# A change to a kernel

A Trainium2 kernel in Tile for eight cores. Each change is traced through the code before it is run; then its result is given, and at the end why.

## The inputs

From the reference program:

~~~python
kernel_name = 'mk_xattn_ffn_d1_seqx_r2_817f7c'
~~~

The reference program's inputs, by name, type and shape, before any split over the cores:

~~~text
x: bfloat16 [4, 1024, 512]
ctx_1024: bfloat16 [4, 1024, 512]
L0_ffn_W_r: bfloat16 [512, 512]
L0_ffn_W_k: bfloat16 [512, 512]
L0_ffn_W_v: bfloat16 [512, 512]
L0_ffn_mu_r: bfloat16 [512]
L0_ffn_mu_k: bfloat16 [512]
~~~

## The kernel

This version passes the check below.

~~~python
import numpy as np
import ml_dtypes
from contextlib import ExitStack
import concourse.bass as bass
from concourse import mybir
from concourse.libnrt import PhysicalAddress, get_dma_mask_from_physical, logical_to_physical_core_id
F32 = mybir.dt.float32
BF = mybir.dt.bfloat16
I32 = mybir.dt.int32
A = mybir.AluOpType
AF = mybir.ActivationFunctionType
BIG = 1.0e30
LANES, W, LAG = 32, 32, 2
S = (1024 + LAG * (LANES - 1)) // 2
CH = 32
NCH = (S + CH - 1) // CH
PADR = 64
RT = 5
SL = (PADR + RT * 128) * W
EPS = 1e-5
NT = NCH * CH + 1
GR = 16
TLAG = 36
NE = 644
NC = 69
def input_shard_spec():
    return {
        "x": (("core_a", "core_b"), None, None),
        "ctx_1024": (("core_a", "core_b"), None, None),
    }
def dap(t, off, dims):
    a = t[:].flatten() if len(t.shape) > 1 else t[:]
    return bass.AP(a.tensor, a.offset + off, [list(q) for q in dims])
def start_table():
    tab = np.zeros((2, NC), np.int32)
    for e in range(NC):
        if e < 32:
            f, b = (0, e), (0, 0, 31 - e)
        elif e < 64:
            f, b = (0, e - 32), (0, 0, max(30 - (e - 32), 0))
        else:
            di, db = [(1, 0), (0, 1), (2, 0), (1, 1), (0, 2)][e - 64]
            f, b = (di, 31), (1, db, 31)
        tab[0, e] = (S - 1 - f[0]) * 1024 + f[1]
        loc = 31 - b[0]
        tab[1, e] = (S - 1 - b[1] - LAG * loc) * 1024 + b[2] + W * loc
    return tab
def kernel(tc, ins, outs):
    nc = tc.nc
    x, ctx = ins["x"], ins["ctx_1024"]
    wr, wk, wv = ins["L0_ffn_W_r"], ins["L0_ffn_W_k"], ins["L0_ffn_W_v"]
    mur, muk = ins["L0_ffn_mu_r"], ins["L0_ffn_mu_k"]
    out = outs[0]
    DVE = nc.vector
    eye = np.eye(128, dtype=np.float32)
    tab_perm = nc.inline_tensor(np.stack([eye, eye[:, ::-1]]).astype(ml_dtypes.bfloat16), name="tab_perm")
    tab_jf = nc.inline_tensor(np.ascontiguousarray(eye[:, ::-1]), name="tab_jf")
    tab_dir = nc.inline_tensor(np.stack([np.zeros((128, 1)), np.ones((128, 1))]).astype(np.float32), name="tab_dir")
    tab_col = nc.inline_tensor(np.broadcast_to(np.arange(513, dtype=np.float32), (128, 513)).copy(), name="tab_col")
    tab_row = nc.inline_tensor((639.0 - 2048.0 - np.arange(NE, dtype=np.float32)).reshape(1, NE), name="tab_row")
    tab_pos = nc.inline_tensor(np.broadcast_to(1.0 + 4.0 * np.arange(NT, dtype=np.float32), (LANES, NT)).copy(), name="tab_pos")
    tab_start = nc.inline_tensor(start_table(), name="tab_start")
    edge = np.zeros((LANES, 1), np.float32)
    edge[LANES - 1] = BIG
    tab_edge = nc.inline_tensor(edge, name="tab_edge")
    pid = nc.partition_id()
    d = pid % 2
    with ExitStack() as st:
        cp = st.enter_context(tc.sbuf_pool(name="const", bufs=1))
        dp = st.enter_context(tc.tile_pool(name="dram", bufs=1, space=bass.MemoryType.DRAM))
        ps = st.enter_context(tc.psum_pool(name="ps", bufs=2))
        pst = st.enter_context(tc.psum_pool(name="pst", bufs=2))
        wp = st.enter_context(tc.sbuf_pool(name="work", bufs=2))
        dst = ExitStack()
        dpp = dst.enter_context(tc.sbuf_pool(name="dpp", bufs=1))
        epst = cp.tile([128, 1], F32, name="epst")
        nc.vector.memset(epst[:], EPS)
        perm = cp.tile([128, 128], BF, name="perm")
        dirv = cp.tile([128, 1], F32, name="dirv")
        nc.gpsimd.dma_start(out=perm[:], in_=tab_perm[bass.ds(d, 1), :, :].rearrange("o p f -> (o p) f"))
        Dd = dp.tile([LANES, SL], F32, name="Dd")
        pads = dpp.tile([LANES, GR, W], F32, name="pads", tag="E21")
        nc.vector.memset(pads[:], BIG)
        for q in range(PADR * W // 512):
            nc.gpsimd.dma_start(out=dap(Dd, q * 512, [[SL, LANES], [1, 512]]), in_=pads[:].rearrange("p a b -> p (a b)"))
        xTh = dpp.tile([128, 4, 1024], BF, name="xTh")
        xTl = dpp.tile([128, 4, 1024], BF, name="xTl")
        cT = dpp.tile([128, 4, RT * 128], BF, name="cT")
        augx = dpp.tile([6, 1024], BF, name="augx")
        augc = dpp.tile([6, RT * 128], BF, name="augc")
        pos = dpp.tile([LANES, NT], F32, name="pos")
        nc.gpsimd.dma_start(out=pos[:], in_=tab_pos[:, :])
        def split3(src, cols, c0):
            h = wp.tile([128, 1], F32, name="sp_h")
            nc.gpsimd.tensor_copy(cols[:, c0:c0 + 1], src)
            nc.gpsimd.tensor_tensor(out=h[:], in0=src, in1=cols[:, c0:c0 + 1], op=A.subtract)
            nc.gpsimd.tensor_copy(cols[:, c0 + 1:c0 + 2], h[:])
            nc.gpsimd.tensor_tensor(out=cols[:, c0 + 2:c0 + 3], in0=h[:], in1=cols[:, c0 + 1:c0 + 2], op=A.subtract)
        def trans(dst_, src, pm):
            p = pst.tile([128, 512], BF, name="tp")
            for k in range(4):
                nc.tensor.transpose(p[:, k * 128:(k + 1) * 128], src[:, k * 128:(k + 1) * 128], pm[:])
            nc.scalar.copy(dst_, p[:].rearrange("p (k f) -> p k f", k=4))
        def tr_aug(dst_, cols, pm):
            p = pst.tile([128, 512], BF, name="tpa")
            nc.tensor.transpose(p[0:6, 0:128], cols[:, 0:6], pm[:])
            nc.scalar.copy(dst_, p[0:6, 0:128])
        def halfneg(src):
            hv = wp.tile([128, 1], F32, name="hv")
            nc.gpsimd.tensor_scalar(out=hv[:], in0=src, scalar1=-0.5, scalar2=None, op0=A.mult)
            return hv
        def ctile(t, q=None):
            ct = wp.tile([128, 512], BF, name="ct")
            off = t * 128 + d * (896 - 256 * t)
            (q or nc.sync).dma_start(out=ct[:], in_=ctx[0, bass.ds(off, 128), :])
            sq = wp.tile([128, 512], BF, name="junk")
            aa = wp.tile([128, 1], F32, name="caa")
            nc.scalar.activation(sq[:], ct[:], AF.Square, accum_out=aa[:])
            ha = halfneg(aa[:])
            cols = wp.tile([128, 6], BF, name="ccols")
            nc.gpsimd.memset(cols[:], 1.0)
            split3(ha[:], cols, 3)
            trans(cT[:, :, t * 128:(t + 1) * 128], ct, perm)
            tr_aug(augc[:, t * 128:(t + 1) * 128], cols, perm)
        def ln_stats(src, sfx, np_=128):
            bs = wp.tile([128, 6], F32, name="bs" + sfx)
            nc.vector.bn_stats(bs[0:np_, :], src)
            mv = wp.tile([128, 2], F32, name="mv" + sfx)
            nc.vector.bn_aggr(mv[0:np_, :], bs[0:np_, :])
            rs = wp.tile([128, 1], F32, name="rs" + sfx)
            nc.scalar.activation(rs[0:np_, :], mv[0:np_, 1:2], AF.Sqrt, bias=epst[0:np_, :])
            nc.vector.reciprocal(rs[0:np_, :], rs[0:np_, :])
            return mv, rs
        xin = [dpp.tile([128, 4, 512], BF, name=f"xin{i}", tag=f"wn{i}") for i in range(2)]
        xcols = dpp.tile([128, 8, 6], BF, name="xcols")
        nc.gpsimd.memset(xcols[:], 1.0)
        xmv = dpp.tile([128, 8, 2], F32, name="xmv")
        xrs = dpp.tile([128, 8], F32, name="xrs")
        keepx = {}
        def xload(t, q):
            off = t * 128 + d * (896 - 256 * t)
            q.dma_start(out=xin[t // 4][:, t % 4, :], in_=x[0, bass.ds(off, 128), :])
        sp = dpp.tile([128, 9, 3], BF, name="sp")
        caa = dpp.tile([128, 1], F32, name="caa0")
        def xA(t):
            bs = wp.tile([128, 6], F32, name="bsx")
            nc.vector.bn_stats(bs[:], xin[t // 4][:, t % 4, :])
            nc.vector.bn_aggr(xmv[:, t, :], bs[:])
        def xR(b):
            nc.scalar.activation(xrs[:, b:b + 4], xmv[:, b:b + 4, 1], AF.Sqrt, bias=epst[:])
            nc.vector.reciprocal(xrs[:, b:b + 4], xrs[:, b:b + 4])
        scr = dpp.tile([128, NT * 33], F32, name="scr", tag="Tb")
        def xB(t):
            xn = scr[:, t * 512:(t + 1) * 512]
            nc.vector.tensor_scalar(out=xn, in0=xin[t // 4][:, t % 4, :], scalar1=xmv[:, t, 0:1], scalar2=xrs[:, t:t + 1], op0=A.subtract, op1=A.mult)
            xh = wp.tile([128, 512], BF, name="xh")
            nc.scalar.copy(xh[:], xn)
            xl = wp.tile([128, 512], BF, name="xl")
            nc.gpsimd.tensor_tensor(out=xl[:], in0=xn, in1=xh[:], op=A.subtract)
            keepx[t] = (xh, xl)
        def xH(t):
            trans(xTh[:, :, t * 128:(t + 1) * 128], keepx[t][0], perm)
        def xL(t):
            p = pst.tile([128, 512], BF, name="tp")
            for k in range(4):
                nc.tensor.transpose(p[:, k * 128:(k + 1) * 128], keepx[t][1][:, k * 128:(k + 1) * 128], perm[:])
            o = xTl[:, :, t * 128:(t + 1) * 128]
            i = p[:].rearrange("p (k f) -> p k f", k=4)
            if t < 4:
                nc.vector.tensor_copy(o, i)
            else:
                nc.scalar.copy(o, i)
        def xsplit(b, eng, withc):
            n = 5 if withc else 4
            hb = dpp.tile([128, 5], F32, name=f"hb{b}")
            h1 = dpp.tile([128, 5], F32, name=f"hc{b}")
            if withc:
                eng.tensor_scalar(out=hb[:, 4:5], in0=caa[:], scalar1=-0.5, scalar2=None, op0=A.mult)
            eng.tensor_tensor(out=hb[:, 0:4], in0=xmv[:, b:b + 4, 1], in1=xrs[:, b:b + 4], op=A.mult)
            yield
            eng.tensor_tensor(out=hb[:, 0:4], in0=hb[:, 0:4], in1=xrs[:, b:b + 4], op=A.mult)
            yield
            eng.tensor_scalar(out=hb[:, 0:4], in0=hb[:, 0:4], scalar1=-256.0, scalar2=None, op0=A.mult)
            yield
            v = sp[:, b:b + n, :] if b == 0 else sp[:, 5:9, :]
            eng.tensor_copy(v[:, :, 0], hb[:, 0:n])
            yield
            eng.tensor_tensor(out=h1[:, 0:n], in0=hb[:, 0:n], in1=v[:, :, 0], op=A.subtract)
            yield
            eng.tensor_copy(v[:, :, 1], h1[:, 0:n])
            yield
            eng.tensor_tensor(out=v[:, :, 2], in0=h1[:, 0:n], in1=v[:, :, 1], op=A.subtract)
            yield
            eng.tensor_copy(xcols[:, b:b + 4, 0:3], v[:, 0:4, :])
            if withc:
                eng.tensor_copy(ccol[:, 3:6], sp[:, 4, :])
            p = pst.tile([128, 512], BF, name="tpa")
            for q in range(4):
                nc.tensor.transpose(p[0:6, q * 128:(q + 1) * 128], xcols[:, b + q, :], perm[:])
            nc.scalar.copy(augx[:, b * 128:(b + 4) * 128], p[0:6, :])
            if withc:
                tr_aug(augc[:, 0:128], ccol, perm)
        ccol = dpp.tile([128, 6], BF, name="ccol")
        nc.gpsimd.memset(ccol[:], 1.0)
        def ctile0():
            ct = wp.tile([128, 512], BF, name="ct")
            off = d * 896
            nc.scalar.dma_start(out=ct[:], in_=ctx[0, bass.ds(off, 128), :])
            return ct
        def ctile0b(ct):
            sq = wp.tile([128, 512], BF, name="junk")
            nc.scalar.activation(sq[:], ct[:], AF.Square, accum_out=caa[:])
            trans(cT[:, :, 0:128], ct, perm)
        def dtile(r, c0, ncol):
            p = ps.tile([128, 512], F32, name="pd")
            rr = slice(r * 128, (r + 1) * 128)
            cc = slice(c0, c0 + ncol)
            for k in range(4):
                nc.tensor.matmul(p[:, 0:ncol], cT[:, k, rr], xTh[:, k, cc], start=(k == 0), stop=False)
                nc.tensor.matmul(p[:, 0:ncol], cT[:, k, rr], xTl[:, k, cc], start=False, stop=False)
            nc.tensor.matmul(p[:, 0:ncol], augc[:, rr], augx[:, cc], start=False, stop=True)
            d2 = wp.tile([128, 512], F32, name="d2")
            nc.scalar.activation(d2[:, 0:ncol], p[:, 0:ncol], AF.Relu, scale=-2.0)
            nc.scalar.activation(d2[:, 0:ncol], d2[:, 0:ncol], AF.Sqrt)
            nc.sync.dma_start(
                out=dap(Dd, (c0 // W) * SL + (PADR + r * 128) * W, [[W, 128], [SL, ncol // W], [1, W]]),
                in_=d2[:, 0:ncol].rearrange("p (l c) -> p l c", c=W))
        P33 = 33
        Dt = [dpp.tile([LANES, CH, P33], F32, name=f"Dt{i}") for i in range(2)]
        for t_ in Dt:
            nc.gpsimd.memset(t_[:, :, 0:1], 0.0)
            nc.gpsimd.memset(t_[0:1, :, 0:1], BIG)
        Rt = [dpp.tile([LANES, CH, P33], F32, name=f"Rt{i}") for i in range(2)]
        Mt = [dpp.tile([LANES, CH, P33], F32, name=f"Mt{i}") for i in range(2)]
        nc.gpsimd.memset(Mt[0][:, 0:2, 0:1], BIG)
        Rm = dpp.tile([LANES, P33], F32, name="Rm")
        nc.gpsimd.memset(Rm[:], BIG)
        nc.gpsimd.memset(Rm[0:1, 0:1], 0.0)
        E1 = [dpp.tile([LANES, GR, W], F32, name=f"E1{i}") for i in range(2)]
        E2 = [dpp.tile([LANES, GR, W], F32, name=f"E2{i}") for i in range(2)]
        Bt = [dpp.tile([LANES, GR, W], F32, name=f"Bt{i}") for i in range(3)]
        tiny = cp.tile([LANES, 1], F32, name="tiny")
        nc.gpsimd.memset(tiny[:], 1.0e-35)
        ka1 = cp.tile([LANES, 1], F32, name="ka1")
        nc.gpsimd.memset(ka1[:], -2047.5)
        khf = cp.tile([LANES, 1], F32, name="khf")
        nc.gpsimd.memset(khf[:], 0.5)
        def loadD(k, s0=0, n=CH):
            nc.sync.dma_start(
                out=Dt[k % 2][:, s0:s0 + n, 1:33],
                in_=dap(Dd, (k * CH + s0 + PADR) * W, [[SL - LAG * W, LANES], [W, n], [1, W]]))
        def Rrow(t, a, b):
            if t < 0:
                return Rm[:, a:b]
            return Rt[(t // CH) % 2][:, t % CH, a:b]
        def Mrow(t, a, b):
            return Mt[(t // CH) % 2][:, t % CH, a:b]
        def xD(q):
            dtile(0, q * 128, 128)
            loadD(0, q * 8, 8)
        mask = [31] + list(range(31))
        where = {}
        bend = []
        nt = [0]
        groups = [(q, GR) for q in range(0, 512, GR)] + [(q, 8) for q in range(512, 528, 8)]
        ng = [0]
        def bulk(t0, n):
            g = ng[0]
            ng[0] += 1
            if t0 >= 496 and not bend:
                bend.append(dpp.tile([LANES, 64, W], F32, name="bend", tag="xTh"))
            b = bend[0][:, t0 - 496:t0 - 496 + n, :] if t0 >= 496 else Bt[g % 3][:, 0:n, :]
            for q in range(n):
                where[t0 + q] = b[:, q, :]
            k, o = t0 // CH, t0 % CH
            e1, e2 = E1[g % 2], E2[g % 2]
            R, M = Rt[k % 2], Mt[k % 2]
            a = 0
            if o == 0:
                nc.gpsimd.tensor_tensor(out=e1[:, 0, :], in0=Rrow(t0 - 1, 1, 33), in1=Rrow(t0 - 1, 0, 32), op=A.subtract)
                a = 1
            nc.gpsimd.tensor_tensor(out=e1[:, a:n, :], in0=R[:, o - 1 + a:o - 1 + n, 1:33], in1=R[:, o - 1 + a:o - 1 + n, 0:32], op=A.subtract)
            nc.gpsimd.tensor_tensor(out=e2[:, 0:n, :], in0=R[:, o:o + n, 0:32], in1=M[:, o:o + n, 1:33], op=A.subtract)
            nc.scalar.activation(e1[:, 0:n, :], e1[:, 0:n, :], AF.Sign, bias=tiny[:])
            nc.scalar.activation(e1[:, 0:n, :], e1[:, 0:n, :], AF.Identity, scale=-2048.5, bias=ka1[:])
            nc.scalar.activation(e2[:, 0:n, :], e2[:, 0:n, :], AF.Sign, bias=tiny[:])
            nc.scalar.activation(e2[:, 0:n, :], e2[:, 0:n, :], AF.Identity, scale=0.5, bias=khf[:])
            nc.gpsimd.tensor_tensor(out=e2[:, 0:n, :], in0=e2[:, 0:n, :], in1=e1[:, 0:n, :], op=A.mult)
            pa = pos[:, t0 + 1:t0 + 1 + n]
            pb = bass.AP(pa.tensor, pa.offset, [list(q) for q in pa.ap] + [[0, W]])
            nc.gpsimd.tensor_tensor(out=b, in0=e2[:, 0:n, :], in1=pb, op=A.add)
        def bulk_dve(t0, n, et, h):
            k, o = t0 // CH, t0 % CH
            e1, e2 = et[:, h:h + 8, :], et[:, h + 32:h + 40, :]
            R, M = Rt[k % 2], Mt[k % 2]
            b = bend[0][:, t0 - 496:t0 - 496 + n, :]
            for q in range(n):
                where[t0 + q] = b[:, q, :]
            V = nc.vector
            V.tensor_tensor(out=e1[:, 0:n, :], in0=R[:, o - 1:o - 1 + n, 0:32], in1=R[:, o - 1:o - 1 + n, 1:33], op=A.is_le)
            yield
            V.tensor_tensor(out=e2[:, 0:n, :], in0=M[:, o:o + n, 1:33], in1=R[:, o:o + n, 0:32], op=A.is_le)
            yield
            V.tensor_scalar(out=e1[:, 0:n, :], in0=e1[:, 0:n, :], scalar1=-4097.0, scalar2=1.0, op0=A.mult, op1=A.add)
            yield
            V.tensor_tensor(out=e2[:, 0:n, :], in0=e2[:, 0:n, :], in1=e1[:, 0:n, :], op=A.mult)
            yield
            pa = pos[:, t0 + 1:t0 + 1 + n]
            pb = bass.AP(pa.tensor, pa.offset, [list(q) for q in pa.ap] + [[0, W]])
            V.tensor_tensor(out=b, in0=e2[:, 0:n, :], in1=pb, op=A.add)
            yield
        def tmax(t):
            nc.vector.tensor_tensor(out=Tb[:, t + 1, 1:33], in0=Tb[:, t, 0:32], in1=where[t], op=A.max)
        wt, mix = {}, {}
        def wprep(nm, w_, m_):
            wn = dpp.tile([128, 4, 512], BF, name="wn", tag="wn1" if nm == "r" else "wn0")
            nc.sync.dma_start(out=wn[:], in_=w_[:, :].rearrange("(n p) c -> p n c", p=128))
            w1 = cp.tile([128, 4, 512], BF, name="w1" + nm)
            if m_ is not None:
                mb_ = cp.tile([128, 4], BF, name="mub" + nm)
                nc.sync.dma_start(out=mb_[:], in_=m_[:].rearrange("(k p) -> p k", p=128))
                mf = cp.tile([128, 4], F32, name="muf" + nm)
                nc.gpsimd.tensor_copy(mf[:], mb_[:])
                mn = cp.tile([128, 4], F32, name="mun" + nm)
                nc.gpsimd.tensor_scalar(out=mn[:], in0=mf[:], scalar1=-1.0, scalar2=1.0, op0=A.mult, op1=A.add)
                mix[nm] = (mf, mn)
            if nm == "k":
                wt["ka"] = wa = cp.tile([128, 4, 512], BF, name="wka")
                wt["kb"] = wb = cp.tile([128, 4, 512], BF, name="wkb")
            for k in range(4):
                p = pst.tile([128, 512], BF, name="tp")
                for n in range(4):
                    nc.tensor.transpose(p[:, n * 128:(n + 1) * 128], wn[:, n, k * 128:(k + 1) * 128], ident[:])
                nc.scalar.copy(w1[:, k, :], p[:])
                if nm == "k":
                    nc.scalar.activation(wa[:, k, :], p[:], AF.Identity, scale=mf[:, k:k + 1])
                    nc.scalar.activation(wb[:, k, :], p[:], AF.Identity, scale=mn[:, k:k + 1])
            wt[nm] = w1
        with tc.manual_schedule(engines={e_.engine for e_ in (nc.vector, nc.sync, nc.scalar, nc.gpsimd, nc.tensor)}):
            dum = cp.tile([128, 1], F32, name="dum")
            nc.scalar.activation(dum[:], epst[:], AF.Sqrt)
            ct0 = ctile0()
            for q in range(8):
                xload(q, nc.sync)
            for q in range(4):
                xA(q)
            ctile0b(ct0)
            xR(0)
            g = xsplit(0, nc.vector, True)
            next(g)
            xB(0)
            next(g)
            next(g)
            next(g)
            xB(1)
            next(g)
            next(g)
            next(g)
            xH(0)
            next(g, None)
            xB(2)
            xL(0)
            xH(1)
            dtile(0, 0, 128)
            xB(3)
            xL(1)
            xH(2)
            dtile(0, 128, 128)
            loadD(0, 0, 8)
            xA(4)
            xL(2)
            xH(3)
            dtile(0, 256, 128)
            loadD(0, 8, 8)
            xA(5)
            xL(3)
            xA(6)
            xA(7)
            dtile(0, 384, 128)
            loadD(0, 16, 8)
            xR(4)
            loadD(0, 24, 8)
            g = xsplit(4, nc.vector, False)
            for t in range(4, 8):
                next(g)
                if t > 5:
                    xH(t - 2)
                    xL(t - 2)
                xB(t)
                if t > 5:
                    next(g)
            next(g)
            next(g, None)
            for t in range(4, 8):
                if t > 5:
                    xH(t)
                    xL(t)
                dtile(0, t * 128, 128)
                if t > 4:
                    loadD(1, (t - 5) * 8, 8)
            loadD(1, 24, 8)
            Tb = dpp.tile([LANES, NT, P33], I32, name="Tb", tag="Tb")
            nc.gpsimd.tensor_scalar(out=Tb[:, :, 0], in0=pos[:], scalar1=-1.0, scalar2=None, op0=A.add)
            nc.gpsimd.memset(Tb[:, 0, 1:33], 0)
            ev = cp.tile([1, NE], I32, name="ev")
            nc.gpsimd.memset(ev[:], 0)
            tot = cp.tile([LANES, NC], F32, name="tot")
            nc.gpsimd.memset(tot[:], -3.0e38)
            mx = cp.tile([LANES, 32], F32, name="mx")
            nc.gpsimd.memset(mx[:], 0.0)
            me = cp.tile([LANES, 32], F32, name="me")
            nc.gpsimd.memset(me[:], 0.0)
        with tc.manual_schedule(engines={nc.vector.engine, nc.sync.engine}):
            for t in range(S):
                k = t // CH
                if t % CH == 4 and k >= 1 and k + 1 < NCH:
                    loadD(k + 1)
                    if k % 4 == 1 and k // 4 + 1 < RT:
                        r = k // 4 + 1
                        ctile(r)
                        dtile(r, 0, 512)
                        if r < 4:
                            dtile(r, 512, 512)
                if t == 64:
                    ident = cp.tile([128, 128], BF, name="ident")
                    nc.sync.dma_start(out=ident[:], in_=tab_perm[0, :, :])
                    jf = cp.tile([128, 128], F32, name="jf")
                    nc.sync.dma_start(out=jf[:], in_=tab_jf[:, :])
                    nc.sync.dma_start(out=dirv[:], in_=tab_dir[bass.ds(d, 1), :, :].rearrange("o p f -> (o p) f"))
                    edg = cp.tile([LANES, 1], F32, name="edg")
                    nc.sync.dma_start(out=edg[:], in_=tab_edge[:, :])
                    stt = cp.tile([1, NC], I32, name="stt")
                    nc.sync.dma_start(out=stt[:], in_=tab_start[bass.ds(d, 1), :])
                    rowc = cp.tile([1, NE], F32, name="rowc")
                    nc.sync.dma_start(out=rowc[:], in_=tab_row[:, :])
                    col = cp.tile([128, 513], F32, name="col")
                    nc.sync.dma_start(out=col[:], in_=tab_col[:, :])
                if t == 160:
                    wprep("k", wk, muk)
                if t == 224:
                    wprep("r", wr, mur)
                if t == 288:
                    wprep("v", wv, None)
                if t == 352:
                    cN = cp.tile([128, 8, 512], BF, name="cN")
                    nc.sync.dma_start(out=cN[:], in_=ctx[0, :, :].rearrange("(n p) c -> p n c", p=128))
                    xm = cp.tile([128, 4, 512], BF, name="xm")
                    nc.sync.dma_start(out=xm[:], in_=x[0, bass.ds(d * 512, 512), :].rearrange("(n p) c -> p n c", p=128))
                    xhalo = cp.tile([1, 512], BF, name="xhalo")
                    nc.sync.dma_start(out=xhalo[:], in_=x[0, bass.ds(d * 511, 1), :])
                nc.vector.tensor_tensor(out=Mrow(t, 1, 33), in0=Rrow(t - 1, 0, 32), in1=Rrow(t - 1, 1, 33), op=A.min)
                if t >= 1 and t + 1 < S:
                    nc.vector.stream_shuffle(Mrow(t + 1, 0, 1), Rrow(t - 1, 32, 33), mask)
                if t >= S - 20 and nt[0] < t - 17:
                    tmax(nt[0])
                    nt[0] += 1
                nc.vector.tensor_tensor_scan(Rrow(t, 0, 33), Mrow(t, 0, 33), Dt[k % 2][:, t % CH, :], BIG, A.min, A.add)
                if nt[0] <= t - (TLAG if t < S - 20 else 16):
                    tmax(nt[0])
                    nt[0] += 1
                for g0, gn in groups:
                    if g0 + gn - 1 == t:
                        bulk(g0, gn)
            pay = cp.tile([LANES, 34], F32, name="pay")
            nc.vector.tensor_copy(pay[:, 33:34], Rrow(S - 3, 32, 33))
            nc.vector.tensor_copy(pay[:, 32:33], Rrow(S - 2, 32, 33))
            nc.vector.tensor_copy(pay[:, 0:32], Rrow(S - 1, 1, 33))
            pe = cp.tile([LANES, 8, 34], F32, name="pe")
            with tc.collective(replica_groups=[list(range(8))], shared_outs=[pe[:]], sems=1) as cc:
                (rs_,) = cc.sems
                cc.remote_dma_broadcast_einops(pe[:], pay[:], remote_sem=rs_, repeat="R p f -> S p R f")
                cc.wait_inc(rs_, 16, acquire=[pe[:]])
            vp = (nc.vector.partition_id() // 2) * 2
            et = dpp.tile([LANES, 64, W], F32, name="et", tag="xTl")
            pr0 = cp.tile([LANES, 2, 34], F32, name="pr0")
            xr_ = cp.tile([LANES, 34], F32, name="xr_")
            yr_ = cp.tile([LANES, 3], F32, name="yr_")
            mi = cp.tile([LANES, 8], mybir.dt.uint32, name="mi")
            met = cp.tile([LANES, 32], F32, name="met")
            mxt = cp.tile([LANES, 32], F32, name="mxt")
            mx2 = cp.tile([1, 8], F32, name="mx2")
            mi2 = cp.tile([1, 8], mybir.dt.uint32, name="mi2")
            mie = cp.tile([1, 32], I32, name="mie")
            mil = cp.tile([1, 1], I32, name="mil")
            def rev(ap, n):
                return bass.AP(ap.tensor, ap.offset + n - 1, [list(ap.ap[0]), [-1, n]])
            def meet():
                f = pr0[:, 0, :]
                def neg(o, a_, b_):
                    nc.vector.scalar_tensor_tensor(out=o, in0=a_, scalar=-1.0, in1=b_, op0=A.mult, op1=A.subtract)
                yield nc.vector.tensor_copy(pr0[:], pe[:, bass.ds(vp, 2), :])
                yield nc.vector.stream_shuffle(xr_[:], pr0[:, 1, :], [31 - q for q in range(32)])
                nc.vector.stream_shuffle(yr_[:], pr0[:, 1, 31:34], [max(30 - q, 0) for q in range(32)])
                yield neg(tot[:, 0:32], f[:, 0:32], rev(xr_[:, 0:32], 32))
                nc.vector.tensor_scalar(out=yr_[:], in0=yr_[:], scalar1=edg[:], scalar2=None, op0=A.add)
                yield neg(tot[:, 32:63], f[:, 0:31], rev(xr_[:, 0:31], 31))
                neg(tot[:, 64:65], f[:, 32:33], yr_[:, 0:1])
                yield neg(tot[:, 65:66], f[:, 31:32], yr_[:, 1:2])
                neg(tot[:, 66:67], f[:, 33:34], yr_[:, 0:1])
                yield neg(tot[:, 67:68], f[:, 32:33], yr_[:, 1:2])
                yield neg(tot[:, 68:69], f[:, 31:32], yr_[:, 2:3])
                yield nc.vector.max(mx[:, 0:8], tot[:])
                yield nc.vector.max_index(mi[:], mx[:, 0:8], tot[:])
                nc.vector.transpose(mxt[:], mx[:])
                yield nc.vector.tensor_copy(me[:, 0:1], mi[:, 0:1])
                yield nc.vector.max(mx2[:], mxt[0:1, :])
                yield nc.vector.transpose(met[:], me[:])
                yield nc.vector.max_index(mi2[:], mx2[:], mxt[0:1, :])
                yield nc.vector.tensor_copy(mie[:], met[0:1, :])
                yield nc.vector.tensor_copy(mil[:], mi2[:, 0:1])
            def rows_to(n, last):
                for _ in range(n):
                    if nt[0] < last:
                        tmax(nt[0])
                        nt[0] += 1
            ba, bb, mt = bulk_dve(528, 8, et, 0), bulk_dve(536, S - 536, et, 8), meet()
            for g_ in (ba, ba, bb, ba, bb, ba, bb):
                next(g_)
            rows_to(1, 528)
            next(ba)
            rows_to(1, 528)
            for _ in bb:
                rows_to(2, 536)
            rows_to(2, 536)
            while nt[0] < S:
                rows_to(1, S)
                next(mt, None)
            for _ in mt:
                pass
        eng = nc.sync
        sg1 = 1 - (eng.partition_id() % 2) * 2
        WHY = "the backtrack only visits cells of the table and stops when the row turns negative"
        with tc.tile_critical(name="walk"):
            ri, rj, rv, rt, rx, rs0 = [eng.alloc_register(n) for n in ("wi", "wj", "wv", "wt", "wx", "ws")]
            def alu(o, x_, y_, op):
                eng.reg_alu(o, x_, y_, op)
            def idx(rg, lo, hi):
                return nc.s_assert_within(eng.snap(rg, donate=True), lo, hi, skip_runtime_bounds_check_because=WHY)
            l0 = eng.value_load(mil[0:1, 0:1], min_val=0, max_val=LANES - 1)
            e0 = eng.value_load(mie[0:1, bass.ds(l0, 1)], min_val=0, max_val=NC - 1)
            eng.reg_load(rv, stt[0:1, bass.ds(e0, 1)])
            alu(ri, rv, 10, A.logical_shift_right)
            alu(rt, ri, 1024, A.mult)
            alu(rj, rv, rt, A.subtract)
            eng.reg_mov(rv, sg1 * l0)
            alu(rt, rv, LAG, A.mult)
            alu(ri, ri, rt, A.subtract)
            alu(rt, rv, W, A.mult)
            alu(rj, rj, rt, A.add)
            alu(rt, rj, ri, A.subtract)
            alu(rt, rt, 2048, A.add)
            alu(rt, rt, 2, A.mult)
            eng.reg_mov(rs0, 639)
            alu(rs0, rs0, ri, A.subtract)
            eng.store(ev[0:1, bass.ds(idx(rs0, 0, NE - 1), 1)], rt)
            def hop(lane, ra, rb):
                alu(ra, ri, 33, A.mult)
                alu(ra, ra, rj, A.add)
                alu(ra, ra, (LAG * lane + 1) * 33 + 1 - W * lane, A.add)
                eng.reg_load(rv, Tb[:].rearrange("p a b -> p (a b)")[lane:lane + 1, bass.ds(idx(ra, 0, NT * 33 - 1), 1)])
                alu(rx, rv, 2, A.logical_shift_right)
                alu(rt, rx, LAG * lane + 1, A.subtract)
                alu(rj, rj, ri, A.subtract)
                alu(rj, rj, rt, A.add)
                alu(rx, rx, 4, A.mult)
                alu(rx, rv, rx, A.subtract)
                alu(rv, rx, 1, A.logical_shift_right)
                alu(ri, rt, rv, A.subtract)
                alu(rt, rv, 2, A.mult)
                alu(rx, rx, rt, A.subtract)
                alu(rj, rj, rx, A.subtract)
                alu(rt, rj, ri, A.subtract)
                alu(rt, rt, 2048, A.add)
                alu(rt, rt, 2, A.mult)
                alu(rt, rt, rv, A.add)
                alu(rb, rx, ri, A.subtract)
                alu(rb, rb, 639, A.add)
                eng.store(ev[0:1, bass.ds(idx(rb, 0, NE - 1), 1)], rt)
            def rjge(v):
                return eng.snap(rj, donate=True) >= v
            for grp in range(LANES // 8 - 1, -1, -1):
                with eng.If_cmp(rj, grp * 8 * W, "IS_GE"):
                    for lane in range(grp * 8 + 7, grp * 8 - 1, -1):
                        regs = [eng.alloc_register(f"w{c}{lane}") for c in "abcd"]
                        with eng.If_cmp(rj, lane * W, "IS_GE"):
                            hop(lane, *regs[0:2])
                            with eng.While(lambda: rjge(lane * W)):
                                hop(lane, *regs[2:4])
                        for r_ in regs:
                            eng.free_register(r_)
        dst.close()
        lp = st.enter_context(tc.sbuf_pool(name="late", bufs=1))
        late = tc.manual_schedule(engines={e_.engine for e_ in (nc.vector, nc.scalar, nc.gpsimd, nc.tensor)})
        late.__enter__()
        evu = lp.tile([1, NE], I32, name="evu")
        nc.vector.tensor_scalar(out=evu[:], in0=ev[:], scalar1=1, scalar2=None, op0=A.bitwise_and)
        evk = lp.tile([1, NE], I32, name="evk")
        nc.vector.tensor_scalar(out=evk[:], in0=ev[:], scalar1=1, scalar2=None, op0=A.logical_shift_right)
        U = lp.tile([1, NE], F32, name="Uf")
        nc.gpsimd.tensor_copy(U[:], evu[:])
        Kf = lp.tile([1, NE], F32, name="Kf")
        nc.vector.tensor_copy(Kf[:], evk[:])
        keep = lp.tile([1, NE], F32, name="keep")
        nc.vector.tensor_scalar(out=keep[:], in0=Kf[:], scalar1=0.0, scalar2=None, op0=A.is_equal)
        fill = lp.tile([1, NE], F32, name="fill")
        nc.vector.tensor_tensor_scan(fill[:], keep[:], Kf[:], 0.0, A.mult, A.add)
        unc = lp.tile([1, NE], F32, name="unc")
        nc.vector.tensor_scalar(out=unc[:], in0=fill[:], scalar1=0.0, scalar2=4097.0, op0=A.is_equal, op1=A.mult)
        ES = lp.tile([1, 2, NE], F32, name="ES")
        nc.vector.tensor_tensor(out=ES[:, 0, :], in0=fill[:], in1=rowc[:], op=A.add)
        nc.vector.scalar_tensor_tensor(out=ES[:, 1, 0:640], in0=ES[:, 0, 1:641], scalar=1.0, in1=U[:, 1:641], op0=A.add, op1=A.subtract)
        nc.vector.tensor_tensor(out=ES[:, 1, 0:640], in0=ES[:, 1, 0:640], in1=unc[:, 0:640], op=A.add)
        one = lp.tile([1, 1], F32, name="one")
        nc.gpsimd.memset(one[:], 1.0)
        pm = ps.tile([128, 512], F32, name="pm", tag="pd")
        for a in range(2):
            for n in range(5):
                nc.tensor.matmul(pm[:, a * 5 + n:a * 5 + n + 1], ES[0:1, a, n * 128:(n + 1) * 128], one[:], start=True, stop=True)
        warm = pst.tile([128, 512], F32, name="warm", tag="tpa")
        def keep_clock(n):
            for q in range(n):
                nc.tensor.matmul(warm[:], ident[:], cN[:, q, :], start=True, stop=True)
        keep_clock(7)
        mine = lp.tile([128, 10], F32, name="mine")
        nc.vector.tensor_copy(mine[:], pm[:, 0:10])
        every = lp.tile([128, 8, 10], F32, name="every")
        with tc.collective(replica_groups=[list(range(8))], shared_outs=[every[:]], sems=1) as cc:
            (rs2,) = cc.sems
            cc.remote_dma_broadcast_einops(every[:], mine[:], remote_sem=rs2, repeat="R p f -> S p R f")
            cc.wait_inc(rs2, 16, acquire=[every[:]])
        pr = lp.tile([128, 2, 10], F32, name="pr")
        pb = (nc.vector.partition_id() // 2) * 2
        nc.vector.tensor_copy(pr[:], every[:, bass.ds(pb, 2), :])
        jp = pst.tile([128, 512], F32, name="jp", tag="tp")
        nc.tensor.matmul(jp[:, 0:10], jf[:], pr[:, 0, :], start=True, stop=True)
        keep_clock(2)
        L0 = lp.tile([128, 2, 8], F32, name="L0")
        L1 = lp.tile([128, 2, 8], F32, name="L1")
        nc.vector.memset(L0[:, 0, 5:8], 9000.0)
        nc.vector.memset(L0[:, 1, 5:8], -9000.0)
        nc.vector.memset(L1[:, 0, 0:3], 9000.0)
        nc.vector.memset(L1[:, 1, 0:3], -9000.0)
        nc.vector.tensor_scalar(out=L1[:, :, 3:8], in0=pr[:, 1, :].rearrange("p (a n) -> p a n", a=2), scalar1=-1.0, scalar2=1023.0, op0=A.mult, op1=A.add)
        nc.vector.tensor_copy(L0[:, 0, 0:5], rev(jp[:, 5:10], 5))
        nc.vector.tensor_copy(L0[:, 1, 0:5], rev(jp[:, 0:5], 5))
        LH = lp.tile([128, 2, 8], F32, name="LH")
        nc.vector.tensor_tensor(out=LH[:, 0, :], in0=L0[:, 0, :], in1=L1[:, 0, :], op=A.min)
        nc.vector.tensor_tensor(out=LH[:, 1, :], in0=L0[:, 1, :], in1=L1[:, 1, :], op=A.max)
        shv = lp.tile([128, 1], F32, name="shv")
        nc.vector.tensor_scalar(out=shv[:], in0=dirv[:], scalar1=512.0, scalar2=-1.0, op0=A.mult, op1=A.add)
        LHc = lp.tile([128, 2, 8], F32, name="LHc")
        nc.vector.tensor_scalar(out=LHc[:], in0=LH[:], scalar1=shv[:], scalar2=None, op0=A.subtract)
        half = lp.tile([128, 8], F32, name="half")
        nc.vector.tensor_tensor(out=half[:], in0=LH[:, 1, :], in1=LH[:, 0, :], op=A.subtract)
        nc.vector.tensor_scalar(out=half[:], in0=half[:], scalar1=0.5, scalar2=None, op0=A.mult)
        nmid = lp.tile([128, 8], F32, name="nmid")
        nc.vector.tensor_tensor(out=nmid[:], in0=LH[:, 1, :], in1=LH[:, 0, :], op=A.add)
        nc.vector.tensor_scalar(out=nmid[:], in0=nmid[:], scalar1=-0.5, scalar2=shv[:], op0=A.mult, op1=A.add)
        Sel = lp.tile([128, 8, 513], BF, name="Sel")
        x1 = lp.tile([128, 4, 512], F32, name="x1")
        hT = lp.tile([128, 4, 513], BF, name="hT")
        kaT = lp.tile([128, 4, 512], BF, name="kaT")
        oo = lp.tile([128, 4, 512], BF, name="oo")
        eo = [lp.tile([128, 8, 512], BF, name=f"eo{m}") for m in range(4)]
        ap_ = {m: ps.tile([128, 512], F32, name="at", tag="pd" if m % 2 == 0 else "pd2") for m in (1, 2, 3, 0)}
        gp = lp.tile([128, 513], F32, name="selg7")
        nc.gpsimd.tensor_scalar(out=gp[:], in0=col[:], scalar1=LHc[:, 0, 7:8], scalar2=LHc[:, 1, 7:8], op0=A.max, op1=A.min)
        g0 = lp.tile([128, 513], F32, name="selg0")
        nc.vector.tensor_scalar(out=g0[:], in0=col[:], scalar1=LHc[:, 0, 0:1], scalar2=LHc[:, 1, 0:1], op0=A.max, op1=A.min)
        nc.vector.tensor_tensor(out=Sel[:, 0, :], in0=g0[:], in1=col[:], op=A.is_equal)
        def att_x(m):
            nc.tensor.matmul(ap_[m][:], ident[:], xm[:, m, :], start=True, stop=False)
        def att_n(m, n):
            nc.tensor.matmul(ap_[m][:], Sel[:, n, 1 + m * 128:1 + (m + 1) * 128], cN[:, n, :], start=False, stop=(n == 7))
        for m in (1, 2, 3, 0):
            att_x(m)
        for n in range(8):
            if n == 7:
                nc.vector.tensor_tensor(out=Sel[:, n, :], in0=gp[:], in1=col[:], op=A.is_equal)
            elif n > 0:
                g = lp.tile([128, 513], F32, name=f"selg{1 + n % 3}", tag=f"selg{1 + n % 3}")
                nc.scalar.activation(g[:], col[:], AF.Abs, bias=nmid[:, n:n + 1])
                nc.vector.tensor_scalar(out=Sel[:, n, :], in0=g[:], scalar1=half[:, n:n + 1], scalar2=None, op0=A.is_le)
            att_n(1, n)
            att_n(2, n)
        for n in range(8):
            att_n(3, n)
        bsl = {m: lp.tile([128, 6], F32, name=f"bsl{m}") for m in range(4)}
        mvl = {m: lp.tile([128, 2], F32, name=f"mvl{m}") for m in range(4)}
        rsl = {m: lp.tile([128, 1], F32, name=f"rsl{m}") for m in range(4)}
        nml = {m: lp.tile([128, 1], F32, name=f"nml{m}") for m in range(4)}
        hhl = {}
        def bn(m):
            nc.vector.bn_stats(bsl[m][:], ap_[m][:])
            nc.vector.bn_aggr(mvl[m][:], bsl[m][:])
            nc.scalar.activation(rsl[m][:], mvl[m][:, 1:2], AF.Sqrt, bias=epst[:])
        def rc(m):
            rc_v(m)
            rc_a(m)
        def rc_v(m):
            nc.vector.reciprocal(rsl[m][:], rsl[m][:])
            nc.vector.scalar_tensor_tensor(out=nml[m][:], in0=mvl[m][:, 0:1], scalar=-1.0, in1=rsl[m][:], op0=A.mult, op1=A.mult)
        def rc_a(m):
            hhl[m] = lp.tile([128, 512], BF, name=f"hhl{m}")
            nc.scalar.activation(hhl[m][:], ap_[m][:], AF.Identity, bias=nml[m][:], scale=rsl[m][:])
        def tp(m):
            q = pst.tile([128, 512], BF, name="tp")
            for k in range(4):
                nc.tensor.transpose(q[:, k * 128:(k + 1) * 128], hhl[m][:, k * 128:(k + 1) * 128], ident[:])
            nc.vector.tensor_copy(hT[:, :, 1 + m * 128:1 + (m + 1) * 128], q[:].rearrange("p (k f) -> p k f", k=4))
        def xc(m):
            nc.scalar.copy(x1[:, m, :], ap_[m][:])
        hal = lp.tile([128, 4], BF, name="hal")
        hev = lp.tile([128, 8, 4], BF, name="hev")
        def halo_send():
            nc.vector.tensor_copy(hal[:], hT[:, :, 512])
            with tc.collective(replica_groups=[list(range(8))], shared_outs=[hev[:]], sems=1) as cc:
                cc.remote_dma_broadcast_einops(hev[:], hal[:], remote_sem=cc.sems[0], repeat="R p f -> S p R f")
                cc.wait_inc(cc.sems[0], 16, acquire=[hev[:]])
        def halo_use():
            nc.vector.tensor_scalar(out=hT[:, :, 0], in0=hev[:, bass.ds(pb, 1), :].rearrange("p a f -> p (a f)"),
                                    scalar1=dirv[:], scalar2=None, op0=A.mult)
        rx = lp.tile([128, 4, 512], BF, name="rx")
        kx = lp.tile([128, 4, 256], BF, name="kx")
        tms = {}
        def mix_a(key, nm, t0, ks=range(4)):
            for k in ks:
                tms[key, k] = lp.tile([128, 256], F32, name=f"tm{key}{k}")
                if k < 2:
                    nc.scalar.activation(tms[key, k][:], hT[:, k, 1 + t0:257 + t0], AF.Identity, scale=mix[nm][0][:, k:k + 1])
                else:
                    nc.gpsimd.tensor_scalar(out=tms[key, k][:], in0=hT[:, k, 1 + t0:257 + t0], scalar1=mix[nm][0][:, k:k + 1], scalar2=None, op0=A.mult)
        def mix_b(key, nm, t0, dst_, ks=range(4)):
            for k in ks:
                nc.vector.scalar_tensor_tensor(out=dst_[:, k, :], in0=hT[:, k, t0:256 + t0], scalar=mix[nm][1][:, k:k + 1], in1=tms[key, k][:], op0=A.mult, op1=A.add)
        def ffn_k(hv, dd):
            t0 = hv * 256
            p = (pst.tile([128, 512], F32, name="pk", tag="tpa") if dd % 2 else ps.tile([128, 512], F32, name="pd")) if hv else ps.tile([128, 512], F32, name="pd")
            ds_ = slice(dd * 128, (dd + 1) * 128)
            for k in range(4):
                if hv == 1:
                    nc.tensor.matmul(p[:, 0:256], wt["ka"][:, k, ds_], hT[:, k, 1 + t0:257 + t0], start=(k == 0), stop=False)
                    nc.tensor.matmul(p[:, 0:256], wt["kb"][:, k, ds_], hT[:, k, t0:256 + t0], start=False, stop=(k == 3))
                else:
                    nc.tensor.matmul(p[:, 0:256], wt["k"][:, k, ds_], kx[:, k, :], start=(k == 0), stop=(k == 3))
            rl = wp.tile([128, 512], F32, name="rl", tag="d2")
            nc.scalar.activation(rl[:, 0:256], p[:, 0:256], AF.Relu)
            nc.vector.tensor_tensor(out=kaT[:, dd, t0:t0 + 256], in0=rl[:, 0:256], in1=rl[:, 0:256], op=A.mult)
        def ffn_r(m):
            p = pst.tile([128, 512], F32, name="pd3", tag="tpa")
            for k in range(4):
                nc.tensor.matmul(p[:], rx[:, k, m * 128:128 + m * 128], wt["r"][:, k, :], start=(k == 0), stop=(k == 3))
            sg = wp.tile([128, 512], F32, name="sg", tag="xn")
            nc.scalar.activation(sg[:], p[:], AF.Sigmoid)
            return sg
        def ffn_v(m, sg, cuts, eng3=None):
            p2 = ps.tile([128, 512], F32, name="pd2")
            for c0, c1 in cuts:
                for k in range(4):
                    nc.tensor.matmul(p2[:, c0:c1], kaT[:, k, m * 128:(m + 1) * 128], wt["v"][:, k, c0:c1], start=(k == 0), stop=(k == 3))
                nc.vector.tensor_tensor(out=sg[:, c0:c1], in0=sg[:, c0:c1], in1=p2[:, c0:c1], op=A.mult)
                (eng3 or nc.vector).tensor_tensor(out=oo[:, m, c0:c1], in0=sg[:, c0:c1], in1=x1[:, m, c0:c1], op=A.add)
        sgd = lp.tile([128, 1], F32, name="sgd")
        bn(1)
        bn(2)
        rc(1)
        bn(3)
        rc(2)
        rc(3)
        for n in range(4):
            att_n(0, n)
        tp(1)
        for n in range(4, 7):
            att_n(0, n)
        tp(2)
        att_n(0, 7)
        xc(1)
        xc(2)
        tp(3)
        mix_a("r1", "r", 256, (2, 3))
        halo_send()
        bn(0)
        ffn_k(1, 0)
        nc.scalar.activation(sgd[:], epst[:], AF.Sigmoid)
        rc_v(0)
        ffn_k(1, 1)
        mix_b("r1", "r", 256, rx[:, :, 256:512], (2, 3))
        rc_a(0)
        ffn_k(1, 2)
        mix_a("r1", "r", 256, (0, 1))
        mix_b("r1", "r", 256, rx[:, :, 256:512], (0, 1))
        ffn_k(1, 3)
        tp(0)
        mix_a("k0", "k", 0)
        mix_a("r0", "r", 0)
        halo_use()
        mix_b("k0", "k", 0, kx)
        sg2 = ffn_r(2)
        xc(3)
        ffn_v(2, sg2, [(0, 512)])
        mix_b("r0", "r", 0, rx[:, :, 0:256])
        sg3 = ffn_r(3)
        xc(0)
        ffn_v(3, sg3, [(0, 512)])
        for dd in range(4):
            ffn_k(0, dd)
        sg0 = ffn_r(0)
        ffn_v(0, sg0, [(0, 512)])
        sg1_ = ffn_r(1)
        ffn_v(1, sg1_, [(0, 256), (256, 512)])
        late.__exit__(None, None, None)
        PIECES = [(2, 0, 512), (3, 0, 512), (0, 0, 512), (1, 0, 256), (1, 256, 512)]
        outv = out[:, :, :].rearrange("b t c -> (b t) c").rearrange("(r m p) c -> m p r c", r=8, p=128)
        with tc.collective(replica_groups=[list(range(8))], shared_outs=[e[:] for e in eo], sems=5) as cc:
            for arm in tc.SwitchCoreId([mybir.EngineType.Pool, mybir.EngineType.SP]):
                me = arm.logical % 8
                src = logical_to_physical_core_id(arm.logical, arm.node_id_4)
                if me != 0:
                    dst = logical_to_physical_core_id(arm.logical - me, arm.node_id_4)
                    peer = PhysicalAddress.from_phys(dst, node_id=arm.node_id_4)
                    mask = get_dma_mask_from_physical(src, dst)
                    for q, (m, c0, c1) in enumerate(PIECES):
                        cc.remote_dma(eo[m][:, me, c0:c1], oo[:, m, c0:c1], remote_sem=cc.sems[q], pid=peer.pnc,
                                      routing_id=peer.rid, dma_engine_mask=mask)
                else:
                    cc.wait_entry_barrier(synchronizes=[e[:] for e in eo])
                    for q, (m, c0, c1) in enumerate(PIECES):
                        nc.sync.dma_start(out=outv[m][:, 0, c0:c1], in_=oo[:, m, c0:c1])
                        n = 0
                        for r in range(1, 8):
                            other = logical_to_physical_core_id(arm.logical + r, arm.node_id_4)
                            n += bin(get_dma_mask_from_physical(other, src)).count("1")
                        cc.wait_inc(cc.sems[q], n, acquire=[eo[m][:, 1:8, c0:c1]])
                        nc.sync.dma_start(out=outv[m][:, 1:8, c0:c1], in_=eo[m][:, 1:8, c0:c1])
~~~

## The check

Each version is built for the chip and then run in the instruction-level simulator with its race detector on. The run must end, and the outputs must be finite and agree with the reference within bounds. A version can fail by a data race, a semaphore race, a deadlock, NaN or inf, wrong values, a read of memory that it has not written, or a refusal by the build. The simulator fills memory that was never written with NaN and refuses most reads of bytes that still belong to an earlier tile. Tile gives a tile its slot at its first write; tiles of one tag take their slots in the order in which the code first writes them, while other ready work may be reordered; a deadlock over slots is found when the kernel is built.

## Change 1, to the kernel above

~~~diff
--- before.py
+++ after.py
@@ -58,7 +58,7 @@
     tab_dir = nc.inline_tensor(np.stack([np.zeros((128, 1)), np.ones((128, 1))]).astype(np.float32), name="tab_dir")
     tab_col = nc.inline_tensor(np.broadcast_to(np.arange(513, dtype=np.float32), (128, 513)).copy(), name="tab_col")
     tab_row = nc.inline_tensor((639.0 - 2048.0 - np.arange(NE, dtype=np.float32)).reshape(1, NE), name="tab_row")
-    tab_pos = nc.inline_tensor(np.broadcast_to(1.0 + 4.0 * np.arange(NT, dtype=np.float32), (LANES, NT)).copy(), name="tab_pos")
+    tab_pos = nc.inline_tensor(4.0 * (np.arange(NT, dtype=np.float32)[None, :] - LAG * np.arange(LANES, dtype=np.float32)[:, None] + 63.0), name="tab_pos")
     tab_start = nc.inline_tensor(start_table(), name="tab_start")
     edge = np.zeros((LANES, 1), np.float32)
     edge[LANES - 1] = BIG
@@ -242,7 +242,7 @@
         tiny = cp.tile([LANES, 1], F32, name="tiny")
         nc.gpsimd.memset(tiny[:], 1.0e-35)
         ka1 = cp.tile([LANES, 1], F32, name="ka1")
-        nc.gpsimd.memset(ka1[:], -2047.5)
+        nc.gpsimd.memset(ka1[:], -2047.0)
         khf = cp.tile([LANES, 1], F32, name="khf")
         nc.gpsimd.memset(khf[:], 0.5)
         def loadD(k, s0=0, n=CH):
@@ -282,7 +282,7 @@
             nc.gpsimd.tensor_tensor(out=e1[:, a:n, :], in0=R[:, o - 1 + a:o - 1 + n, 1:33], in1=R[:, o - 1 + a:o - 1 + n, 0:32], op=A.subtract)
             nc.gpsimd.tensor_tensor(out=e2[:, 0:n, :], in0=R[:, o:o + n, 0:32], in1=M[:, o:o + n, 1:33], op=A.subtract)
             nc.scalar.activation(e1[:, 0:n, :], e1[:, 0:n, :], AF.Sign, bias=tiny[:])
-            nc.scalar.activation(e1[:, 0:n, :], e1[:, 0:n, :], AF.Identity, scale=-2048.5, bias=ka1[:])
+            nc.scalar.activation(e1[:, 0:n, :], e1[:, 0:n, :], AF.Identity, scale=-2049.0, bias=ka1[:])
             nc.scalar.activation(e2[:, 0:n, :], e2[:, 0:n, :], AF.Sign, bias=tiny[:])
             nc.scalar.activation(e2[:, 0:n, :], e2[:, 0:n, :], AF.Identity, scale=0.5, bias=khf[:])
             nc.gpsimd.tensor_tensor(out=e2[:, 0:n, :], in0=e2[:, 0:n, :], in1=e1[:, 0:n, :], op=A.mult)
@@ -301,7 +301,7 @@
             yield
             V.tensor_tensor(out=e2[:, 0:n, :], in0=M[:, o:o + n, 1:33], in1=R[:, o:o + n, 0:32], op=A.is_le)
             yield
-            V.tensor_scalar(out=e1[:, 0:n, :], in0=e1[:, 0:n, :], scalar1=-4097.0, scalar2=1.0, op0=A.mult, op1=A.add)
+            V.tensor_scalar(out=e1[:, 0:n, :], in0=e1[:, 0:n, :], scalar1=-4098.0, scalar2=2.0, op0=A.mult, op1=A.add)
             yield
             V.tensor_tensor(out=e2[:, 0:n, :], in0=e2[:, 0:n, :], in1=e1[:, 0:n, :], op=A.mult)
             yield
@@ -400,7 +400,7 @@
                     loadD(1, (t - 5) * 8, 8)
             loadD(1, 24, 8)
             Tb = dpp.tile([LANES, NT, P33], I32, name="Tb", tag="Tb")
-            nc.gpsimd.tensor_scalar(out=Tb[:, :, 0], in0=pos[:], scalar1=-1.0, scalar2=None, op0=A.add)
+            nc.gpsimd.tensor_scalar(out=Tb[:, :, 0], in0=pos[:], scalar1=1.0, scalar2=None, op0=A.add)
             nc.gpsimd.memset(Tb[:, 0, 1:33], 0)
             ev = cp.tile([1, NE], I32, name="ev")
             nc.gpsimd.memset(ev[:], 0)
@@ -531,7 +531,7 @@
         sg1 = 1 - (eng.partition_id() % 2) * 2
         WHY = "the backtrack only visits cells of the table and stops when the row turns negative"
         with tc.tile_critical(name="walk"):
-            ri, rj, rv, rt, rx, rs0 = [eng.alloc_register(n) for n in ("wi", "wj", "wv", "wt", "wx", "ws")]
+            ri, rj, rv, rt, rx, rs0, rd, rk = [eng.alloc_register(n) for n in ("wi", "wj", "wv", "wt", "wx", "ws", "wd", "wk")]
             def alu(o, x_, y_, op):
                 eng.reg_alu(o, x_, y_, op)
             def idx(rg, lo, hi):
@@ -547,44 +547,41 @@
             alu(ri, ri, rt, A.subtract)
             alu(rt, rv, W, A.mult)
             alu(rj, rj, rt, A.add)
-            alu(rt, rj, ri, A.subtract)
-            alu(rt, rt, 2048, A.add)
-            alu(rt, rt, 2, A.mult)
+            alu(rd, rj, ri, A.subtract)
+            alu(rd, rd, 2048, A.add)
+            alu(rt, rd, 2, A.mult)
             eng.reg_mov(rs0, 639)
             alu(rs0, rs0, ri, A.subtract)
             eng.store(ev[0:1, bass.ds(idx(rs0, 0, NE - 1), 1)], rt)
+            eng.reg_mov(rk, 704)
+            alu(ri, ri, 64, A.add)
+            alu(rj, rj, 2112, A.add)
             def hop(lane, ra, rb):
                 alu(ra, ri, 33, A.mult)
                 alu(ra, ra, rj, A.add)
-                alu(ra, ra, (LAG * lane + 1) * 33 + 1 - W * lane, A.add)
+                alu(ra, ra, (LAG * lane + 1) * 33 + 1 - W * lane - 33 * 64 - 2112, A.add)
                 eng.reg_load(rv, Tb[:].rearrange("p a b -> p (a b)")[lane:lane + 1, bass.ds(idx(ra, 0, NT * 33 - 1), 1)])
-                alu(rx, rv, 2, A.logical_shift_right)
-                alu(rt, rx, LAG * lane + 1, A.subtract)
-                alu(rj, rj, ri, A.subtract)
-                alu(rj, rj, rt, A.add)
-                alu(rx, rx, 4, A.mult)
-                alu(rx, rv, rx, A.subtract)
-                alu(rv, rx, 1, A.logical_shift_right)
-                alu(ri, rt, rv, A.subtract)
-                alu(rt, rv, 2, A.mult)
-                alu(rx, rx, rt, A.subtract)
-                alu(rj, rj, rx, A.subtract)
-                alu(rt, rj, ri, A.subtract)
-                alu(rt, rt, 2048, A.add)
-                alu(rt, rt, 2, A.mult)
-                alu(rt, rt, rv, A.add)
-                alu(rb, rx, ri, A.subtract)
-                alu(rb, rb, 639, A.add)
+                eng.drain()
+                alu(rx, rv, 3, A.bitwise_and)
+                alu(rt, rv, 2, A.logical_shift_right)
+                alu(rb, rk, rt, A.subtract)
+                alu(rd, rd, rx, A.add)
+                alu(rd, rd, 1, A.subtract)
+                alu(rx, rx, 1, A.logical_shift_right)
+                alu(ri, rt, rx, A.subtract)
+                alu(rj, rd, ri, A.add)
+                alu(rt, rd, 2, A.mult)
+                alu(rt, rt, rx, A.add)
                 eng.store(ev[0:1, bass.ds(idx(rb, 0, NE - 1), 1)], rt)
             def rjge(v):
                 return eng.snap(rj, donate=True) >= v
             for grp in range(LANES // 8 - 1, -1, -1):
-                with eng.If_cmp(rj, grp * 8 * W, "IS_GE"):
+                with eng.If_cmp(rj, grp * 8 * W + 2112, "IS_GE"):
                     for lane in range(grp * 8 + 7, grp * 8 - 1, -1):
                         regs = [eng.alloc_register(f"w{c}{lane}") for c in "abcd"]
-                        with eng.If_cmp(rj, lane * W, "IS_GE"):
+                        with eng.If_cmp(rj, lane * W + 2112, "IS_GE"):
                             hop(lane, *regs[0:2])
-                            with eng.While(lambda: rjge(lane * W)):
+                            with eng.While(lambda: rjge(lane * W + 2112)):
                                 hop(lane, *regs[2:4])
                         for r_ in regs:
                             eng.free_register(r_)
~~~

### Trace

1. The hunks in order:
- `tab_pos`: a `(LANES, NT)` table that is now lane-dependent and has no low bit. It feeds `pos`.
- `ka1`: -2047.0. In `bulk`, the scale becomes -2049.0.
- `bulk_dve`: -4098.0 and 2.0.
- `Tb[:, :, 0]`: `pos` plus 1 instead of minus 1.
- Walk: registers `rd` and `rk` are added, and `ri`/`rj` are biased by 64 and 2112. `hop` is rewritten with an `eng.drain()`, and the loop thresholds are raised by 2112.
- No pool tag, PSUM bank or semaphore is touched.

2. Table shape and dtype. S = (1024+62)//2 = 543, NCH = 17 and NT = 545. `np.arange(NT)[None, :] - LAG * np.arange(LANES)[:, None] + 63.0` broadcasts (1,545) with (32,1) to (32,545). Both aranges are float32 and the Python scalars keep that dtype. `nc.gpsimd.dma_start(out=pos[:], in_=tab_pos[:, :])` is a matching [32,545] F32 copy. This closes.

3. The codes.
- Old: pos is 4n+1. Left (e2 = 0) has low bits 1, up (e2·e1 = 1) has 2, column 0 has 0, and a diagonal cell has -4096 added.
- New, ACT: Sign = +1 gives -2049-2047 = -4096. Sign = -1 gives 2049-2047 = 2.
- New, DVE: 1·(-4098)+2 = -4096, and 0 gives 2.
- The two paths agree. The new low bits are left 0, column 0 1 and up 2.

4. Does `tmax` still choose correctly? It takes `max(Tb[t, 0:32], where[t])`.
- Within a lane, pos rises by 4 per row, so pos[t+1] exceeds any earlier entry, which is at most pos[t]+2. A left or up cell wins.
- For a diagonal cell the largest pos is lane 0, n = 543: 4·606 = 2424, and 2424-4096 is negative. The smallest pos is lane 31, n = 0: 4·(0-62+63) = 4, so column 0 holds at least 5. `Tb[:, 0, 1:33]` is 0. The diagonal therefore always inherits.
- All values are small integers, exact in fp32 and in the I32 store. This closes.

5. Decoding the row. `rt = rv >> 2` = n-2·lane+63 = (n-(2·lane+1))+64, which is the old row plus 64. `ri` was biased by `alu(ri, ri, 64, A.add)`, after `rs0` and `rd` were taken from the unbiased values. `ri = rt - (c >> 1)` subtracts one only for c = 2 (up). This matches the old rule.

6. Decoding the diagonal. `rd` starts as j-i+2048. The update adds c-1: left -1, edge 0, up +1. The old code gave the same: left lowered j, up lowered i. Then `rj = rd + ri` = j-i+2048+i+64 = j+2112, matching the bias and the thresholds `lane * W + 2112`. The event `2*rd + rx` equals the old `2*(rj-ri+2048)+rv`.

7. Address. `ra` = 33(i+64)+(j+2112)+(2·lane+1)·33+1-32·lane-2112-2112. Since 33·64 = 2112, this is the old flat index. Lane 0 at (0,0): constant 33+1-4224 = -4190; 2112+2112-4190 = 34, which is row 1, column 1 of `Tb` with pitch 33. The constant is now negative (lane 31: 2079+1-992-4224 = -3136), where it was positive before. The registers are already used signed: the passing code holds `rj` = -1 and moves `sg1 * l0`. Whether this immediate field takes a negative is not stated by the Trainium skill. Two's-complement addition gives the right sum, so only a small residue remains.

8. Event index. `rb = 704 - rt` = 640-i', with i' the unbiased decoded row.
- Left: the old index was 1-i'+639 = 640-i'. Same.
- Up: the old index was 639-(i'-1) = 640-i'. Same.
- Edge: the old index was 639-i', the new one is 640-i'. These differ. Does that move a band?

9. The edge event carries an unchanged d and U = 0, so `fill` already holds its value. Three collisions need testing.
- Does it overwrite an earlier event? An earlier event sits at 640-r. After a left at row r the edge needs at least one diagonal step, so i' ≤ r-1. After an up, i' ≤ r-2. The new index is strictly larger, so nothing is overwritten.
- Does the next hop contradict it? From (i', 32·lane-1), a left or up with decoded row i' writes the same index 640-i' later and replaces it. A lower decoded row means the path enters i'-1 diagonally, with d and U = 0, which is what was stored. A further edge is 32 rows away.
- Did the old store at 639-i' clear something needed? The only possible prior writer there is a left at i'+1, with the same d and U = 0. Its loss changes no filled value.
The moved index is harmless.

10. The end of the walk. At (0,0), lane 0 inherits `Tb[0, 0, 0]` = 4·63+1 = 253: rt = 63, c = 1, ri = 63, rj = 2111, below 2112, so the loop stops. rb = 641, inside NE = 644. The old index was 640. `ES[:, 1, 0:640]` reads `ES[:, 0, 1:641]` and `U[:, 1:641]`, so index 640 is used. With no event there, `keep` is 1 and `fill` carries d; U is 0 from the memset. If row 0 had lefts, they wrote 640 with the same d. The value is identical.

11. A middle trip. Lane 5, cell (100, 170): ri = 164, rj = 2282, rd = 2118. An up decoded at row 97 has n = 97+11 = 108, value 4·(108-10+63)+2 = 646. c = 2, rt = 161, rb = 543, rd = 2119, rx = 1, ri = 160 (row 96), rj = 2279 (column 167). Three diagonal steps take (100,170) to (97,167), then up gives (96,167). Correct; the event is 2·2119+1 = 4239.

12. Register lifetimes. `rv` is loaded, then read by both the AND and the shift before `rt` and `rx` are reused. `rb` is computed from `rt` before `rt` becomes the event. `rk` is set once to 704 and never changed. `rs0` is consumed before `ri` is biased. Two more registers are held. The limit for SP is not given, but four per lane are freed each time.

13. `eng.drain()` sits between `reg_load` and its first use on the same queue, inside `tile_critical`. It waits for that engine's earlier work and depends on no other engine, so it cannot form a cycle. It increments nothing. The reads of `Tb` and stores to `ev` stay on the same engine and inside the same critical block.

14. Weighing. The riskiest change is the shifted edge event, and `alu(rb, rk, rt, A.subtract)` followed by the `fill` scan closes it. What remains is builder acceptance of the negative immediate, `bitwise_and` on registers and `drain`. Nothing printed shows a fault, so the forecast is that this version passes.

Verdict before the run: it passes the check (chance of passing: 86 in 100).

### Result

The version passed the check.

## Why change 1 passed

A near version failed with a data race:

~~~text
concourse.bass_interp.WorkerRaceCondition: Worker process crashed during simulation: 1 (exit code 1)
Worker 1 raised bass_rust.RaceCondition: Single-core race (core 0)
WRITE(ev_521) without proper synchronization with prior op WRITE(ev_521) which a TENSOR_STORE or WRITE instruction posted: outstanding until its engine's next drain or next then_inc for which sequencer_sends_update holds (the TENSOR_STORE's own or a nop(nofuse=True)'s; not a datapath instruction's, an activation table load's or an INC_SWDGE_SEM's); this WRITE is ordered after neither.
[cut]
~~~

From that version to this one:

~~~diff
--- before.py
+++ after.py
@@ -562,4 +562,5 @@
                 alu(ra, ra, (LAG * lane + 1) * 33 + 1 - W * lane - 33 * 64 - 2112, A.add)
                 eng.reg_load(rv, Tb[:].rearrange("p a b -> p (a b)")[lane:lane + 1, bass.ds(idx(ra, 0, NT * 33 - 1), 1)])
+                eng.drain()
                 alu(rx, rv, 3, A.bitwise_and)
                 alu(rt, rv, 2, A.logical_shift_right)
~~~

The place most easily broken is the pair of `ev` stores made by successive hops. By the message's rule, a posted WRITE stays outstanding until the engine's next drain or a qualifying `then_inc`.

The new edge hop stores at 640 - i', where the old one used 639 - i'. A left or up decoded next at row i' stores at 640 - i' too. Repeated lefts in one row also share an index. Such pairs need an order, because the later event must win before `fill` scans it.

The near version lacks only `eng.drain()` after the `reg_load`, and its run stopped on `WRITE(ev_521)` against an earlier `WRITE(ev_521)`. With that line, every hop drains before its own store, so the previous hop's store, or the starting one, is no longer outstanding.

The message does not name the two hops; an edge followed by a left or up is likely. The kernel before the change has no such drain either. Its edge index 639 - i' is below every later index, which removes that pair, but no printed line orders its repeated lefts, or a left at row i'+1 and an edge at row i' right after it, which both store at 639 - i'. Its pass likely rests on the paths taken.

The values hold because all parts of the code change together: `rd` gains c - 1, and `rb` stays within `NE`.

The trace in hindsight. The forecast was right. Steps 3 to 11 decide the values. The store-order risk was only partly closed: step 9 found that a later hop "writes the same index 640-i' later and replaces it" but did not ask what orders the two stores. Step 13 tested the drain only for a cycle, and step 14 says that `rb` and the `fill` scan close the risk, though the near version has both and failed.

Step 9's "A further edge is 32 rows away" holds for an edge that is the very next hop, since only diagonal steps lie between; after a left or up the next edge can be another number of rows away.

The result settles step 7's negative immediate, step 12's two extra registers and step 14's `bitwise_and` and `drain` for the build and simulator. A chip was not run.

To carry over. When a change to a register walk moves the index of a posted store, check whether two successive stores can hit the same element, and find the drain or qualifying increment between them; issue order on one engine did not satisfy the detector here.
